# A change to a kernel

A Trainium2 kernel in raw Bass. Each change is traced through the code before it is run; then its result is given, and at the end why.

## The inputs

The reference program's inputs, by name, type and shape:

~~~text
x: float32 [2, 1024, 256]
ctx_1024: float32 [2, 64, 256]
mask_Bx1xSxS2_bk1: bool [2, 1, 1024, 64]
L0_attn_WQ: float32 [16, 16, 256]
L0_attn_WK: float32 [16, 16, 256]
L0_attn_WV: float32 [16, 16, 256]
L0_attn_WO: float32 [16, 256, 16]
L0_xattn_Wq: float32 [256, 256]
L0_xattn_bq: float32 [256]
L0_xattn_Wk: float32 [256, 256]
L0_xattn_bk: float32 [256]
L0_xattn_Wv: float32 [256, 256]
L0_xattn_bv: float32 [256]
L0_xattn_Wo: float32 [256, 256]
L0_xattn_bo: float32 [256]
L0_ffn_input_ids: int32 [2, 128]
L0_ffn_gate_w: float32 [16, 256]
L0_ffn_gate_b: float32 [16]
L0_ffn_w13: float32 [16, 256, 256]
L0_ffn_w2: float32 [16, 256, 128]
L0_ffn_w13_s: float32 [256, 256]
L0_ffn_w2_s: float32 [256, 128]
~~~

## The kernel

This version passes the check below. Parts that the changes do not touch are left out, as marked.

~~~python
from contextlib import ExitStack
import concourse.bass as bass
from concourse import mybir
F32 = mybir.dt.float32
F32R = mybir.dt.float32r
BF16 = mybir.dt.bfloat16
U8 = mybir.dt.uint8
I32 = mybir.dt.int32
U32 = mybir.dt.uint32
ALU = mybir.AluOpType
ACT = mybir.ActivationFunctionType
AX = mybir.AxisListType
P = 128
B, S, D, H, DH = 2, 1024, 256, 16, 16
KC = D // P
T = B * S
NT = T // P
TB = S // P
S2 = 64
E, TOPK, INTER = 16, 4, 128
XR = D + E + TOPK + 1
REGION = T + P
ROWS = E * REGION + (E - 1) * P
NBK = T * TOPK // P + E - 1
XB, XB4 = 8, 4
YB = 16
PASSES = ((0, 0), (0, 1), (1, 0))
ROUTE_SCALE = 2.5
EPS = 1e-5
SCALE = DH ** -0.5
NEG = -1e30
MASKED = -4e15
HG = 4
NG = B * H // HG
GB = H // HG
VW = DH + 1
HS = 32
SPLIT_Q = (0, 1, 2, 0, 1, 0)
SPLIT_K = (0, 0, 0, 1, 1, 2)
KR = len(SPLIT_Q) * DH
KM = KR + 3
CH = 512
NC = S // CH
GROUPS = (4, 4, 4, 4)
NGR = len(GROUPS)
FIRST = [sum(GROUPS[:q]) for q in range(NGR + 1)]
GMAX = max(GROUPS)
CHUNKS_OF = [[c for c in range(T // CH) if FIRST[q] < 4 * c + 4 <= FIRST[q + 1]] for q in range(NGR)]
GROUP_OF = [[q for q in range(NGR) if FIRST[q] < 4 * c + 4 and FIRST[q + 1] > 4 * c] for c in range(T // CH)]
PIECES = 3
EARLY = 3
NB1 = 32
assert -(-(FIRST[EARLY] * P * TOPK - E * (P - 1)) // P) >= NB1
A_JOBS = []
# ... lines 55 to 60 left out
NA = len(A_JOBS)
B_JOBS = [(c, j, pr) for c in range(NC) for j in range((c + 1) * CH // P) for pr in range(2)]
NB = len(B_JOBS)
A_SLOTS = 17
A_BANKS = (1, 7, 0)
NEXT_A = {17: (0,), 18: (1,), 20: (2,), 21: (3, 4), 22: (5,), 23: (6, 7)}
A_HEAD = sum(len(v) for v in NEXT_A.values())
NV = NB // 2
C0 = CH // P
DIAG = [n for n, (c, j, _) in enumerate(B_JOBS) if P * j >= CH * c]
ND = len(DIAG)
R_SLOT = 14
# ... lines 73 to 97 left out
def vector_order(g):
    out = step_order(g)
    if ("M", 0) not in out:
        return out
    m = out.index(("M", 0))
    early = [s for s in out[:m] if s[0] == "A2"]
    return [s for s in out[:m] if s[0] != "A2"] + [out[m]] + early + out[m + 1:]
LAGS = {"S": 0, "T": 2, "V": 4, "N": 4, "P": 5, "O": 5, "Y": 6, "Z": 7, "X": 8, "L": 9, "R": 9, "Q": 10,
        "W": 11, "K": 12, "I": 12}
SHARED_STEPS = (("G", 3, 0), ("G", 4, 1), ("G", 4, 2), ("E", 4, 0), ("G", 5, 3), ("D", 5, 0), ("E", 5, 1), ("D", 6, 1),
# ... lines 108 to 128 left out
        for kind, after, c in SHARED_STEPS:
# ... lines 130 to 132 left out
def block_steps():
    out = []
    for s in range(-5, NBK):
        for kind, b in (("U", s + 3), ("T", s + 5), ("H", s + 2), ("D", s)):
            if 0 <= b < NBK:
                out.append((kind, b))
    return out
def build(nc, a, out, qk_parts, l_dram, slots, sums_of, marks):
    with ExitStack() as ctx:
        def sb(name, shape, dt):
            return ctx.enter_context(nc.sbuf_tensor(name, shape, dt))
        def sem(name):
            return ctx.enter_context(nc.semaphore(name))
        def wait(eng, s, value):
            if not isinstance(value, int) or value > 0:
                eng.wait_ge(s, value)
# ... lines 149 to 161 left out
        qs = stacks[:, 8192:14336].bitcast(BF16).rearrange("p (u h s) -> p u h s", u=3, h=HG)
        ks = stacks[:, 14336:20480].bitcast(BF16).rearrange("p (u h s) -> p u h s", u=3, h=HG)
# ... lines 164 to 210 left out
        def over_w(words):
            used[0] += words
            return w_mem[:, used[0] - words:used[0]]
# ... lines 214 to 223 left out
        ended = lists_mem[:, 27 * E + 1:30 * E + 3]
        bq = sb("b_q", [P, 2], F32)
        bk = sb("b_k", [P, 2], F32)
        gw = sb("gate_w", [P, KC, E], F32)
        gb = sb("gate_b", [P, E], F32)
        identb = sb("ident_b", [P, P], BF16)
        causA = sb("caus_a", [P, P], BF16)
        identf = sb("ident_f", [P, P], F32)
        lsum = sb("l_sum", [P, 3, HG * S // P], F32)
        lrec = sb("l_rec", [P, 3, HG * S // P], F32)
        hm = sb("head_mask", [P, 8], F32)
        half = sb("minus_half", [P, 1], F32)
        nmx = sb("neg_max", [P, NC, HG, TB], F32)
# ... lines 237 to 272 left out
        later = rtop.rearrange("p t e -> p (t e)")[:, XB4 * E:XB4 * (E + TOPK)].rearrange("p (u k) -> p u k", u=XB4)
        place = rtop.rearrange("p t e -> p (t e)")[:, XB4 * (E + TOPK):XB4 * (E + TOPK + 1)]
        rows_part = comb.rearrange("p t e -> p (t e)")[:, 0:3 * E + 1]
        tabrow = picked_mem[0:2, 0:P].bitcast(I32)
        ones = nmx[:].rearrange("p c h i -> p (c h i)").bitcast(BF16)
        slot_base = nm[:].rearrange("p u n -> p (u n)")[:, 0:2 * E].bitcast(BF16)
        earlier = causA
        assert stacks_at == vg_at + 4 * 3072 and temps_at == stacks_at + 4 * 20480
        w13s = nc.alloc_sbuf_tensor_at("w13_split", [P, E, 2, KC * 2 * INTER], F32R, offset=stacks_at)
        w13r = nc.alloc_sbuf_tensor_at("w13_raw", [P, E, 2, KC * 2 * INTER], F32, offset=stacks_at)
        w2s = nc.alloc_sbuf_tensor_at("w2_split", [P, E, 2, D], F32R, offset=stacks_at + 4 * 16384)
        w2r = nc.alloc_sbuf_tensor_at("w2_raw", [P, E, 2, D], F32, offset=stacks_at + 4 * 16384)
        s13 = nc.alloc_sbuf_tensor_at("s13", [P, KC * 2 * INTER], F32, offset=temps_at + 4 * 4096)
# ... lines 286 to 292 left out
        ps = ctx.enter_context(nc.psum_tensor("ps", [P, 8, CH], F32))
        ld_caus, ld_late = sem("ld_caus"), sem("ld_late")
# ... lines 295 to 298 left out
        ld_stack = [sem(f"ld_stack{u}") for u in range(3)]
        stored = [sem(f"parts_stored{u}") for u in range(2)]
        o_scaled = sem("o_scaled")
        m_loaded, out_stored = sem("m_loaded"), sem("out_stored")
        filled = sem("pool_filled")
# ... lines 304 to 338 left out
        block = ctx.enter_context(nc.Block())
        V_BANKS = (6, 7, 6, 7, 6, 2, 3, 4)
        QK = [(b, o, t) for b in range(B) for o in range(2) for t in range(2)]
        NQK, NVJ = len(QK), NT // 2
# ... lines 343 to 358 left out
        XO = x_order()
        BLOCKS = block_steps()
        routed = []
        PADS_AT, LATE_AT, TURN_AT, ADD_AT = 10, 27, 16, 38
        def y_of(c, i):
            return ps[:, c % 2 + 2 * (i // 2), D * (i % 2):D * (i % 2) + D]
        def kept_by(b):
            return (1, b // 4 + 1) if b % 4 == 3 else (0, b + 1 - (b + 1) // 4)
        KV_TILES = (5, 15)
        LN3_BASE = 2 * NT
        ADDS = ((0, 4), (4, 4), (8, 4), (12, 2), (14, 2))
        FINAL8 = NB1 + E
        FINAL12 = (FIRST[3] * P * TOPK + E * (P - 1)) // P
        LINES_AT = {59: 0, 63: 1, 71: 2, 75: 3}
        WARM = 22
        LINE_ADD, LATE_ADD = 60, NBK - 2 * TOPK
        line_homes = ((on_mem[:, 1024:2048], kept_y[0].rearrange("p t d -> p (t d)")),
                      (kept_y[1].rearrange("p t d -> p (t d)"), on_mem[:, 3584:4096], wxo[:].rearrange("p c d -> p (c d)")))
        def lines_at(c, k, u):
            t = ADDS[c][0] + 2 * u
            if c != 2:
                return accb[:, k, t:t + 2, :]
            home, at = (min(k // 2, 1), k % 2) if u == 0 else ((0, k) if k < 2 else (k - 1, 0))
            return line_homes[u][home][:, 2 * D * at:2 * D * at + 2 * D].rearrange("p (t d) -> p t d", t=2)
        STATS_END = [3 * LN3_BASE + sum(2 * n + 1 for _, n in ADDS[:c + 1]) for c in range(len(ADDS))]
        W_TILE, W_LAG = 4, 4
        W_ACT, W_POOL = NT - W_TILE, NT - W_TILE - W_LAG
        SHARED = E
        def raw_of(e):
            return w13r[:, e, 1], w2r[:, e, 1]
        def part_of(e, part):
            return w13s[:, e, part], w2s[:, e, part]
        @block.sync
        def _(sp):
            def load_w(n):
                sp.dma_start(wqkv[:, :, D * n:D * n + D], a["wqkv"][:, :, D * n:D * n + D]).then_inc(ld_w[n], 16)
            def load_x(n):
                sp.dma_start(xT[:, :, CH * n:CH * n + CH], a["xT"][:, :, CH * n:CH * n + CH]).then_inc(ld_x[n], 16)
            load_w(0)
            load_x(0)
            load_x(1)
            load_w(1)
            load_w(2)
            load_x(2)
            load_x(3)
            for dst, name in ((identb, "identb"), (causA, "causA")):
                sp.dma_start(dst[:], a[name]).then_inc(ld_caus, 16)
            def load_stack(g, which=(0, 1)):
                b, o, g2 = g // GB, g % GB // 2, g % 2
                for t in which:
                    dst, split = ((qs, SPLIT_Q), (ks, SPLIT_K))[t]
                    for at, part in enumerate(split):
                        src = qk_parts[t, b, o, part, 64 * g2:64 * g2 + 64, :].rearrange("(h r) n -> r h n", h=HG)
                        sp.dma_start(dst[at * DH:(at + 1) * DH, g % 3], src).then_inc(ld_stack[g % 3], 16)
            def sums(g):
                base = 48 * g
                sp.wait_ge(o_kept, 2 * g + 2)
                sp.dma_start(l_dram[0, g], on[DH * (1 - g % 2):P:HS, g, :]).then_inc(l_moved, 16)
# ... lines 417 to 423 left out
                if g == 0:
                    sp.wait_ge(filled, 8)
                if g >= 2:
                    sp.wait_ge(o_scaled, g - 1)
# ... lines 428 to 430 left out
                                 l_dram[1, g, h].unsqueeze(0).to_broadcast([DH, S])).then_inc(l_spread[g % 2], 16)
            for n, (b, o, t) in enumerate(QK):
                sp.wait_ge(part_c, n + 1)
                sp.dma_start(qk_parts[t, b, o].rearrange("s p n -> p s n"),
                             parts[:, n % 2]).then_inc(stored[n % 2], 16)
                if n == 1:
                    sp.wait_ge(filled, 2)
                    sp.wait_ge(stored[0], 16)
                    load_stack(0, (0,))
                    sp.wait_ge(stored[1], 16)
                    load_stack(0, (1,))
                if n == 4:
                    load_stack(1)
            for g in range(NG):
                sp.wait_ge(m_row, g + 1)
                for s in range(3):
                    n = HG * TB
                    sp.dma_start(qs[KR + s:KR + s + 1, g % 3].rearrange("o h s -> o (h s)"),
                                 mrow[s * n:(s + 1) * n, :]).then_inc(m_loaded, 16)
                if g == 0:
                    sp.wait_ge(stored[0], 16 * 4)
                    sp.wait_ge(stored[1], 16 * 4)
# ... lines 453 to 455 left out
                    for dst, name in ((x, "x"), (wo1, "wo1"), (wxq, "wxq"), (wxk, "wxk"), (wxv, "wxv"),
                                      (wxo, "wxo"), (ctxT, "ctxT"), (bq, "bq"), (bk, "bk"), (bv, "bv"), (bo, "bo"),
                                      (gw, "gw"), (gb, "gb"), (mask_words, "mask"), (identf, "identf"), (hm, "hm")):
                        sp.dma_start(dst if isinstance(dst, bass.AP) else dst[:], a[name]).then_inc(ld_late, 16)
                if g >= 1 and g + 2 < NG:
                    sp.wait_ge(b_ready, NB * g)
# ... lines 462 to 475 left out
            sp.wait_ge(m_row, NG)
            sp.dma_start(earlier[:], a["earlier"]).then_inc(ld_const, 16)
            sp.dma_start(slot_base, a["slot_base"]).then_inc(ld_const, 16)
            sp.wait_ge(o_scaled, NG)
# ... lines 480 to 494 left out
            def load_lines(n):
                if n == 0:
                    sp.wait_ge(moe_y, 4)
                    for u in range(YB):
                        sp.wait_ge(landed[u], 16 * len(range(u, FINAL8, YB)))
                if n >= 2:
                    sp.wait_ge(acc_in, TOPK * (n - 1))
                sp.dma_start(lineb[n % 2][:], sums_of[0:TOPK * T].rearrange("(k p j) d -> p k j d", k=TOPK, p=P)
                             [:, :, 2 * n:2 * n + 2, :]).then_inc(ld_line[n % 2], 16)
# ... lines 504 to 560 left out
            for t in range(NT):
                sp.wait_ge(ln_done, LN3_BASE + t + 1)
                sp.dma_start(out[:, t, :], x[:, t, :]).then_inc(out_stored, 16)
            sp.wait_ge(out_stored, 16 * NT)
        @block.gpsimd
        def _(pool):
            nc.gpsimd.memset(ks[KR:P], 1.0).then_inc(filled, 1)
            pool.wait_ge(filled, 1)
            for r in range(2):
                sums = DH * (1 - r)
                nc.gpsimd.memset(v_pairs[:, :, r, :, sums:sums + DH], 0.0).then_inc(filled, 1)
            pool.wait_ge(filled, 3)
            for r in range(2):
                sums = DH * (1 - r)
                nc.gpsimd.memset(v_pairs[:, :, r, :, sums:sums + 1], 1.0).then_inc(filled, 1)
            nc.gpsimd.memset(nmx[:], 3e38).then_inc(filled, 1)
            nc.gpsimd.memset(half[:], -0.5).then_inc(filled, 1)
            for n in range(NQK):
                pool.wait_ge(part_b, n + 1)
                nc.gpsimd.tensor_tensor(parts[:, n % 2, 2, :], rest[:, n % 2, :], parts[:, n % 2, 1, :],
                                        ALU.subtract).then_inc(part_c, 1)
                g = n - 4
                if 0 <= g < 3:
                    pool.wait_ge(v_kept, NVJ // B)
                    nc.gpsimd.tensor_copy(vg[:, g], v_all[:, 0:TB, HG * g:HG * g + HG, :]).then_inc(vg_ready, 1)
            pool.wait_ge(stored[0], 16 * 4)
            pool.wait_ge(stored[1], 16 * 4)
            pool.wait_ge(part_c, NQK)
            nc.gpsimd.memset(rl, 0.0).then_inc(filled, 1)
            pool.wait_ge(filled, 8)
            zero = nc.gpsimd.to_reg(0.0)
            def cut(g, n):
                pool.wait_ge(b_exp, g * NB + n + 1)
                diag = pt[:, n % 4, :, 0:P]
                nc.gpsimd.affine_select(diag, diag, [[0, 2], [1, P]], ALU.is_ge, zero, base=0,
                                        channel_multiplier=-1).then_inc(b_cut, 1)
            def normalise(g):
                pool.wait_ge(l_spread[g % 2], 64 * (g // 2 + 1))
                nc.gpsimd.tensor_tensor(on[:, g, :], on[:, g, :], rl[:, g % 2, :], ALU.mult).then_inc(o_scaled, 1)
                if g % 2:
                    pool.wait_ge(o_scaled, g + 1)
                    nc.gpsimd.tensor_tensor(on[:, g, :], on[:, g, :], on[:, g - 1, :], ALU.add).then_inc(o_done, 1)
            for g in range(NG):
                for n in DIAG[:2 * C0]:
                    cut(g, n)
                if 1 <= g < NG - 2:
                    n = g + 2
                    pool.wait_ge(pv_done, NV * g)
                    pool.wait_ge(v_kept, NVJ)
                    nc.gpsimd.tensor_copy(vg[:, n % 3], v_all[:, n // GB * TB:n // GB * TB + TB,
                                                             n % GB * HG:n % GB * HG + HG, :]).then_inc(vg_ready, 1)
                if g >= 2:
                    normalise(g - 2)
                for n in DIAG[2 * C0:]:
                    cut(g, n)
            normalise(NG - 2)
            pool.wait_ge(vg_ready, NG)
            pool.wait_ge(pv_done, NV * NG)
            nc.gpsimd.memset(vbd, 0.0).then_inc(filled, 1)
            for d in range(2):
                pool.wait_ge(filled, 9 + d)
                nc.gpsimd.memset(vbd[S2 * d:S2 * d + S2, :, :, VW * d + DH:VW * d + VW], 1.0).then_inc(filled, 1)
            def power(n):
                pool.wait_ge(ln_chain, 3 * n + 3)
                nc.gpsimd.tensor_tensor(rstd[:, n % 4:n % 4 + 1], ve[:, n % 4:n % 4 + 1], half[:],
                                        ALU.pow).then_inc(ln_pow, 1)
            def w_low(e):
                pool.wait_ge(w_hi, 2 * e + 2)
                for raw, high, low in zip(raw_of(e), part_of(e, 0), part_of(e, 1)):
                    nc.gpsimd.tensor_tensor(low, raw, high, ALU.subtract).then_inc(w_lo, 1)
            for t in range(NT):
                power(t)
                if t >= W_TILE + W_LAG:
                    w_low(t - W_TILE - W_LAG)
            pool.wait_ge(xq_ready, 8)
            nc.gpsimd.memset(biased, -3e38).then_inc(filled, 1)
            pool.wait_ge(ld_late, 16 * 16)
            for kind, n in XO:
                if kind == "S" and n < NT:
                    pool.wait_ge(xT_kept, n + 1)
                    nc.gpsimd.tensor_tensor(x[:, n, :], x[:, n, :], bo, ALU.add).then_inc(bo_added, 1)
                if kind == "S" and n % 2 and W_POOL + n // 2 < E:
                    w_low(W_POOL + n // 2)
                if kind == "Y":
                    power(NT + n)
                if kind == "C":
                    q, t, k = n
                    if (t, k) == (FIRST[q], 0):
                        pool.wait_ge(r_index, q + 1)
                        pool.wait_ge(r_comb, q + 1)
                        pool.wait_ge(ln_done, NT + FIRST[q + 1])
                    pool.indirect_dma_start(
                        slots, bass.IndirectOffsetOnAxis(ridx[:, t, k:k + 1].bitcast(U32), 0),
                        xe[:, t, :], None).then_inc(scattered[q], 16)
            for b in range(NBK):
                u, kept = kept_by(b)
                pool.wait_ge(yb_kept[u], kept)
                pool.indirect_dma_start(sums_of, bass.IndirectOffsetOnAxis(idxs[:, b:b + 1].bitcast(U32), 0),
                                        yb[:, b % YB, :], None).then_inc(landed[b % YB], 16)
        @block.scalar
        def _(act):
            def part_a_of(n):
                act.wait_ge(qk_ready, n + 1)
                if n >= 2:
                    act.wait_ge(stored[n % 2], 16 * (n // 2))
                src = ps[:, 2 + 2 * (n % 2):4 + 2 * (n % 2), :].rearrange("p a b -> p (a b)")
                nc.scalar.activation(parts[:, n % 2, 0, :], src, ACT.Copy).then_inc(part_a, 1)
# ... lines 668 to 671 left out
            act.wait_ge(m_T, 1)
            nc.scalar.activation(mrow[:], ps[0:3 * HG * TB, 0, 0:64].bitcast(BF16), ACT.Copy).then_inc(m_row, 1)
            act.wait_ge(stored[0], 16 * 4)
            act.wait_ge(stored[1], 16 * 4)
            act.wait_ge(part_c, NQK)
            def group(g, order):
                for kind, n in order:
                    if kind == "B":
                        c, j, pr = B_JOBS[n]
                        w = CH * (c + 1) - max(CH * c, P * j)
                        act.wait_ge(b_ready, g * NB + n + 1)
                        wait(act, pv_done, g * NV + ((n - 4) // 2 + 1))
                        nc.scalar.activation(pt[:, n % 4, :, 0:w], ps[:, 2 + 2 * (n % 2):4 + 2 * (n % 2), 0:w],
                                             ACT.Exp, scale=SCALE).then_inc(b_exp, 1)
                    if kind in ("O", "Op"):
                        act.wait_ge(pv_done, g * NV + (C0 if kind == "O" else 0))
                        gi = g if kind == "O" else g - 1
                        nc.scalar.activation(on[:, gi, CH * n:CH * n + CH], ps[:, 6, :], ACT.Copy).then_inc(o_kept, 1)
                    if kind == "M":
                        act.wait_ge(m_T, g + 2)
                        wait(act, m_loaded, g * 48 + 48)
                        nc.scalar.activation(mrow[:], ps[0:3 * HG * TB, 0, 0:64].bitcast(BF16),
                                             ACT.Copy).then_inc(m_row, 1)
            for g in range(NG):
                group(g, step_order(g))
            act.wait_ge(pv_done, NG * NV)
            nc.scalar.activation(on[:, NG - 1, CH:S], ps[:, 6, :], ACT.Copy).then_inc(o_kept, 1)
            act.wait_ge(ld_late, 16 * 16)
            act.wait_ge(b_ready, NB * NG)
            def w_high(e):
                act.wait_ge(ld_we[e // 4], 32)
                for raw, high in zip(raw_of(e), part_of(e, 0)):
                    nc.scalar.activation(high, raw, ACT.Copy).then_inc(w_hi, 1)
# ... lines 705 to 718 left out
            def shared(c):
                act.wait_ge(g_ready, c + 1)
                wait(act, h_done, c - 1)
                nc.scalar.activation(sg[:, c % 2, :], ps[:, c % 2, :], ACT.Silu).then_inc(g_silu, 1)
            def move_y(c):
                act.wait_ge(moe_y, c + 1)
                for u in range(2):
                    nc.scalar.activation(kept_y[c - 2][:, 2 * u:2 * u + 2].rearrange("p t d -> p (t d)"),
                                         ps[:, c % 2 + 2 * u, :], ACT.Copy).then_inc(y_moved, 1)
# ... lines 728 to 796 left out
            def take_root(c):
                t, n = ADDS[c]
                act.wait_ge(ln_chain, STATS_END[c])
                nc.scalar.activation(root[:, 0, t:t + n], ve3[:, t:t + n], ACT.Sqrt).then_inc(ln_root, 1)
            def scale_tile(i):
                act.wait_ge(ln_shift, NT + max(c for c in range(len(ADDS)) if ADDS[c][0] <= i) + 1)
                nc.scalar.activation(x[:, i, :], x[:, i, :], ACT.Identity, bias=nmr3[:, i:i + 1],
                                     scale=rstd3[:, i:i + 1]).then_inc(ln_done, 1)
# ... lines 805 to 810 left out
        def _(dve):
            dve.wait_ge(filled, 7)
            def recip(g, slot):
                dve.wait_ge(l_moved, 48 * g + 32)
                nc.vector.reciprocal(lrec[:, slot, :], lsum[:, slot, :]).then_inc(l_recip, 1)
            def group(g, order):
                for kind, n in order:
                    if kind in ("A", "A2"):
                        i, c, w, h0, nh = A_JOBS[n]
                        ga = g + (1 if kind == "A" else 2)
                        dve.wait_ge(a_ready, ga * NA + n + 1)
                        if n == 0:
                            wait(dve, m_chain, ga * 4)
                        nc.vector.tensor_reduce(nmx[:, c, h0:h0 + nh, i],
                                                ps[:, A_BANKS[n % 3], 0:w * nh].rearrange("p (h k) -> p h k", h=nh),
                                                axis=AX.X, op=ALU.max, negate=True).then_inc(a_max, 1)
                    if kind == "R":
                        recip(g - 1, (g - 1) % 3)
                    if kind == "M":
                        base = (g + 1) * 4
                        flat = [nmx[:, c].rearrange("p h i -> p (h i)") for c in range(NC)]
                        dve.wait_ge(a_max, (g + 2) * NA)
                        nc.vector.tensor_tensor(nm[:, 0, :], flat[0], flat[1], ALU.min).then_inc(m_chain, 1)
                        dve.wait_ge(m_chain, base + 1)
                        wait(dve, m_T, g + 1)
                        nc.vector.tensor_copy(mparts[:, 0, :], nm[:, 0, :]).then_inc(m_chain, 1)
                        dve.wait_ge(m_chain, base + 2)
                        nc.vector.tensor_tensor(nm[:, 1, :], nm[:, 0, :], mparts[:, 0, :],
                                                ALU.subtract).then_inc(m_chain, 1)
                        dve.wait_ge(m_chain, base + 3)
                        nc.vector.tensor_copy(mparts[:, 1, :], nm[:, 1, :]).then_inc(m_chain, 1)
                        dve.wait_ge(m_chain, base + 4)
                        nc.vector.tensor_tensor(mparts[:, 2, :], nm[:, 1, :], mparts[:, 1, :],
                                                ALU.subtract).then_inc(m_cut, 1)
# ... lines 845 to 880 left out
            def norm_stats(n, src, t, slot):
                if not isinstance(n, int) or n >= 4:
                    dve.wait_ge(ln_done, n - 3)
                nc.vector.tensor_tensor(x[:, t, :], src, x[:, t, :], ALU.add).then_inc(ln_in, 1)
                dve.wait_ge(ln_in, n + 1)
                nc.vector.bn_stats(st[:, slot, :], x[:, t, :]).then_inc(ln_chain, 1)
                dve.wait_ge(ln_chain, n * 3 + 1)
                nc.vector.bn_aggr(mv[:, slot, :], st[:, slot, :]).then_inc(ln_chain, 1)
                dve.wait_ge(ln_chain, n * 3 + 2)
                nc.vector.tensor_scalar(ve[:, slot:slot + 1], mv[:, slot, 1:2], EPS, None,
                                        ALU.add).then_inc(ln_chain, 1)
            def norm_apply(n, t, slot):
                dve.wait_ge(ln_pow, n + 1)
                nc.vector.tensor_scalar(x[:, t, :], x[:, t, :], mv[:, slot, 0:1], rstd[:, slot:slot + 1],
                                        ALU.subtract, ALU.mult).then_inc(ln_done, 1)
# ... lines 896 to 918 left out
            def link(instruction, n=1):
                instruction.then_inc(r_chain, 1)
                steps[0] += n
                dve.wait_ge(r_chain, steps[0])
            def norm_shift(n, slot):
                dve.wait_ge(ln_pow, n + 1)
                nc.vector.scalar_tensor_tensor(nmr[:, slot:slot + 1], mv[:, slot, 0:1], -1.0, rstd[:, slot:slot + 1],
                                               ALU.mult, ALU.mult).then_inc(ln_shift, 1)
            def route_scores(q):
                tiles = slice(FIRST[q], FIRST[q + 1])
                if q == 0:
                    dve.wait_ge(filled, 12)
                dve.wait_ge(r_kept, q + 1)
                link(nc.vector.tensor_scalar(score[:, tiles], score[:, tiles], 1.0, None, ALU.add))
                link(nc.vector.reciprocal(score[:, tiles], score[:, tiles]))
                link(nc.vector.tensor_tensor(biased[:, tiles, 0:E], score[:, tiles],
                                             gb[:].unsqueeze(1).to_broadcast([P, GROUPS[q], E]), ALU.add))
            def route_pick(q):
                tiles = slice(FIRST[q], FIRST[q + 1])
                end = FIRST[q + 1] - 1
                for t in range(FIRST[q], end):
                    nc.vector.max(top8[:, t, :], biased[:, t, 0:E]).then_inc(r_chain, 1)
                link(nc.vector.max(top8[:, end, :], biased[:, end, 0:E]), GROUPS[q])
                link(nc.vector.memset(top8[:, tiles, TOPK:8], -3e38))
                for t in range(FIRST[q], end):
                    nc.vector.match_replace(picked[:, t, :], top8[:, t, :], biased[:, t, :], 3e38).then_inc(r_chain, 1)
                link(nc.vector.match_replace(picked[:, end, :], top8[:, end, :], biased[:, end, :], 3e38), GROUPS[q])
# ... lines 946 to 985 left out
            ROUND = float(3 * 2 ** 22)
            def blocks_in(out_, counts, shift):
                n = counts.shape[1]
                link(nc.vector.tensor_scalar(scratch[:, 0:n], counts, shift, 1.0 / P, ALU.add, ALU.mult))
                link(nc.vector.tensor_scalar(scratch[:, 0:n], scratch[:, 0:n], ROUND, None, ALU.add))
                link(nc.vector.tensor_scalar(out_, scratch[:, 0:n], -ROUND, None, ALU.add))
            def run_sums(n, shifts, at):
                for i, s in enumerate(shifts):
                    src, dst = running[(at + i) % 2], running[(at + i + 1) % 2]
                    link(nc.vector.tensor_tensor(dst[:, 2 * E:2 * E + n], src[:, 2 * E:2 * E + n],
                                                 src[:, 2 * E - s:2 * E - s + n], ALU.add))
            def bases_of(n, bounds, ends):
                link(nc.vector.tensor_tensor(base_of[:, 0:n], bounds[:, E:E + n], ends, ALU.subtract))
                link(nc.vector.scalar_tensor_tensor(base_of[:, 0:n], base_of[:, 0:n], float(P), erows[:, 0:n],
                                                    ALU.mult, ALU.add))
            def entries_of(n, ends):
                link(nc.vector.tensor_scalar(ended[:, 1:n + 1], ends, bcol, None, ALU.is_le))
            def experts_of(n):
                link(nc.vector.tensor_tensor(scratch[:, 0:n], ended[:, 0:n], ended[:, 1:n + 1], ALU.subtract))
                link(nc.vector.reduce_sum(onehot[:, 0:E], scratch[:, 0:n // E * E].rearrange("p (l e) -> p e l", e=E),
                                          axis=AX.X))
                link(nc.vector.tensor_tensor(index_e, onehot[:, 0:E], eidx, ALU.mult))
            def rows_of(n):
                nc.vector.tensor_tensor(rows_part[:, 0:n], scratch[:, 0:n], base_of[:, 0:n], ALU.mult).then_inc(r_chain, 1)
                link(nc.vector.reduce_sum(bexp, index_e, axis=AX.X), 2)
                link(nc.vector.reduce_sum(brest, rows_part[:, 0:n], axis=AX.X))
            def table_of():
                nc.vector.tensor_scalar(brow, brest, b128, None, ALU.add).then_inc(r_chain, 1)
                nc.vector.tensor_scalar(tabF[:, 0:1], bexp, float(E - 1), None, ALU.min).then_inc(r_chain, 1)
                link(nc.vector.tensor_scalar(tabF[:, 1:2], brest, b128, float(ROWS - P), ALU.add, ALU.min), 3)
# ... lines 1016 to 1071 left out
            def keep_table(blocks, turned):
                nc.vector.tensor_copy(tabrow[:, blocks], turned[:, blocks]).then_inc(tab_in, 1)
            def shared(c):
                dve.wait_ge(g_silu, c + 1)
                wait(dve, moe_y, c - 1)
                nc.vector.tensor_tensor(hT[:, c % 2, :], ps[:, 2 + c % 2, :], sg[:, c % 2, :],
                                        ALU.mult).then_inc(h_done, 1)
            def add_shared(c):
                dve.wait_ge(moe_y, c + 1)
                for q in GROUP_OF[c]:
                    dve.wait_ge(scattered[q], 16 * TOPK * GROUPS[q])
                for i in range(4):
                    t = 4 * c + i
                    nc.vector.tensor_tensor(x[:, t, :], y_of(c, i), x[:, t, :], ALU.add).then_inc(y_added, 1)
# ... lines 1086 to 1130 left out
            def add_kept(t):
                q = max(q for q in range(NGR) if FIRST[q] <= t)
                dve.wait_ge(scattered[q], 16 * TOPK * GROUPS[q])
                dve.wait_ge(y_moved, (t - 8) // 2 + 1)
                nc.vector.tensor_tensor(x[:, t, :], kept_y[t // 4 - 2][:, t % 4, :], x[:, t, :], ALU.add).then_inc(y_added, 1)
            added = [0]
            def add_line(i):
                u, k = i // TOPK, i % TOPK
                dve.wait_ge(ld_line[u % 2], 16 * (u // 2 + 1))
                dve.wait_ge(y_added, 2 * u + 2)
                wait(dve, acc_in, added[0])
                nc.vector.tensor_tensor(x[:, 2 * u:2 * u + 2], x[:, 2 * u:2 * u + 2], lineb[u % 2][:, k], ALU.add)\
                  .then_inc(acc_in, 1)
                added[0] += 1
            def block_weights(g, part):
                if part == 0 and XB4 * g in (0, NB1):
                    blocks = slice(0, NB1) if g == 0 else slice(NB1, NBK + 1)
                    dve.wait_ge(rows_in, 16 if g == 0 else 32)
                    link(nc.vector.tensor_scalar(own[:, blocks], ohb[:, blocks, E], bcol_kept, None, ALU.add))
                n = min(XB4, NBK - XB4 * g)
# ... lines 1151 to 1205 left out
            def add_own(c):
                t, n = ADDS[c]
                dve.wait_ge(y_added, t + n)
                for u in range(n // 2):
                    dve.wait_ge(ld_acc[c][u if c == 2 else 0], 16 * len(line_homes[u]) if c == 2 else 16)
                    dve.wait_ge(acc_in, added[0])
                    nc.vector.tensor_tensor(x[:, t + 2 * u:t + 2 * u + 2], x[:, t + 2 * u:t + 2 * u + 2],
                                            lines_at(c, 0, u), ALU.add).then_inc(acc_in, 1)
                    added[0] += 1
            def add_sums(c):
                t, n = ADDS[c]
                dve.wait_ge(acc_in, added[0])
                dve.wait_ge(acc_sum, c - 1)
                nc.vector.tensor_tensor(x[:, t:t + n].rearrange("p (u t) d -> p u t d", t=2),
                                        x[:, t:t + n].rearrange("p (u t) d -> p u t d", t=2),
                                        ps[:, t // 2:(t + n) // 2, :].rearrange("p u (t d) -> p u t d", t=2),
                                        ALU.add).then_inc(acc_in, 1)
                added[0] += 1
            def block_stats(c):
                t, n = ADDS[c]
                base = STATS_END[c] - 2 * n - 1
                dve.wait_ge(acc_in, added[0])
                for i in range(n):
                    nc.vector.bn_stats(st3[:, t + i, :], x[:, t + i, :]).then_inc(ln_chain, 1)
                for i in range(n):
                    dve.wait_ge(ln_chain, base + i + 1)
                    nc.vector.bn_aggr(mv3[:, t + i, :], st3[:, t + i, :]).then_inc(ln_chain, 1)
                dve.wait_ge(ln_chain, base + 2 * n)
                nc.vector.tensor_scalar(ve3[:, t:t + n], mv3[:, t:t + n, 1], EPS, None, ALU.add).then_inc(ln_chain, 1)
            def block_norm(c):
                t, n = ADDS[c]
                some = slice(t, t + n)
                dve.wait_ge(ln_root, c + 1)
                link(nc.vector.reciprocal(root[:, 1, some], root[:, 0, some]))
                link(nc.vector.tensor_tensor(root[:, 2, some], root[:, 1, some], ve3[:, some], ALU.mult))
                link(nc.vector.scalar_tensor_tensor(root[:, 3, some], root[:, 2, some], -0.5, root[:, 1, some],
                                                    ALU.mult, ALU.mult))
                link(nc.vector.scalar_tensor_tensor(rstd3[:, some], root[:, 3, some], 1.5, root[:, 1, some],
                                                    ALU.add, ALU.mult))
                nc.vector.scalar_tensor_tensor(nmr3[:, some], mv3[:, some, 0], -1.0, rstd3[:, some], ALU.mult, ALU.mult)\
                  .then_inc(ln_shift, 1)
# ... lines 1247 to 1261 left out
        def _(pe):
            def group(g, order):
                u = g % 3
                for kind, n in order:
                    if kind in ("A", "A2"):
                        i, c, w, h0, nh = A_JOBS[n]
                        ga = g + (1 if kind == "A" else 2)
                        ua = ga % 3
                        if n == 0:
                            pe.wait_ge(ld_stack[ua], ga // 3 * 192 + 192)
                        if n == 2:
                            wait(pe, m_row, ga)
                        wait(pe, a_max, ga * NA + (n - 1 if n < 2 else n - 2))
                        diag = P * (i + 1) <= CH * (c + 1)
                        for s in range(nh):
                            last = nc.tensor.matmul(ps[:, A_BANKS[n % 3], w * s:w * s + w],
                                                    qs[0:KR, ua, h0 + s, P * i:P * i + P],
                                                    ks[0:KR, ua, h0 + s, CH * c:CH * c + w],
                                                    start=True, stop=not diag)
                            if diag:
                                last = nc.tensor.matmul(ps[:, A_BANKS[n % 3], w * (s + 1) - P:w * (s + 1)], identb[:], causA[:],
                                                        start=False, stop=True)
                        last.then_inc(a_ready, 1)
                    if kind == "B":
                        c, j, pr = B_JOBS[n]
                        q0 = max(CH * c, P * j)
                        w = CH * (c + 1) - q0
                        if n == 0:
                            pe.wait_ge(m_loaded, g * 48 + 48)
                        wait(pe, b_exp, g * NB + n - 1)
                        for s in range(2):
                            bank = 2 + 2 * (n % 2) + s
                            last = nc.tensor.matmul(ps[:, bank, 0:w], ks[0:KM, u, 2 * pr + s, P * j:P * j + P],
                                                    qs[0:KM, u, 2 * pr + s, q0:q0 + w], start=True, stop=True)
                        last.then_inc(b_ready, 1)
                    if kind in ("V", "Vp"):
                        product(g * NV + (0 if kind == "V" else -NV), g if kind == "V" else g - 1,
                                u if kind == "V" else (g - 1) % 3, n)
                    if kind == "M":
                        pe.wait_ge(m_cut, g + 2)
                        nc.tensor.transpose(ps[0:3 * HG * TB, 0, 0:64].bitcast(BF16),
                                            mparts[:].rearrange("p s n -> p (s n)"), identb[:]).then_inc(m_T, 1)
            def product(base, g, u, p):
                c, j, _ = B_JOBS[2 * p]
# ... lines 1306 to 1312 left out
                if j == 0:
                    wait(pe, o_kept, g * 2 + c)
                for h in range(HG):
                    last = nc.tensor.matmul(ps[HS * h:HS * h + HS, 6, CH - w:CH], vg[:, u, j, h, :],
# ... lines 1317 to 1319 left out
            for kind, n in P1:
                if kind in ("qk0", "qk1"):
                    b, o, t = QK[n]
                    q = int(kind == "qk1")
                    pe.wait_ge(ld_w[t], 16)
                    pe.wait_ge(ld_x[NC * b + q], 16)
                    if n >= 2:
                        pe.wait_ge(resid, n - 1)
# ... lines 1328 to 1334 left out
                elif kind == "v":
                    pe.wait_ge(ld_w[2], 16)
                    pe.wait_ge(ld_x[2 * n * P // CH], 16)
                    before = max([m for m in range(n) if V_BANKS[m] == V_BANKS[n]], default=-1)
                    wait(pe, v_kept, before + 1)
                    if V_BANKS[n] < 6:
                        pe.wait_ge(resid, NQK)
                    for i in range(2):
                        for k in range(KC):
                            last = nc.tensor.matmul(ps[:, V_BANKS[n], D * i:D * i + D],
                                                    xT[:, k, P * (2 * n + i):P * (2 * n + i) + P],
                                                    wqkv[:, k, 2 * D:3 * D], start=(k == 0), stop=(k == KC - 1))
                    last.then_inc(v_ready, 1)
                else:
                    if kind == "A" and n == 0:
                        pe.wait_ge(ld_caus, 16 * 2)
                        pe.wait_ge(v_kept, 4)
                    group(-1, [(kind, n)])
            pe.wait_ge(resid, NQK)
            pe.wait_ge(v_kept, NVJ)
            pe.wait_ge(filled, 7)
            for g in range(NG):
                group(g, step_order(g))
# ... lines 1358 to 1373 left out
            def transpose_x(t, bank):
                for k in range(KC):
                    last = nc.tensor.transpose(ps[:, bank, P * k:P * k + P], x[:, t, P * k:P * k + P], identf[:])
                last.then_inc(xT_ready, 1)
            for t in range(NT + 4):
                if t < NT:
                    if t >= 2:
                        pe.wait_ge(ln_in, t - 1)
                    pe.wait_ge(o_done, (t // TB + 1) * GB // 2)
                    for q in range(GB // 2):
                        pair = on[:, t // TB * GB + 2 * q + 1, P * (t % TB):P * (t % TB) + P]
# ... lines 1385 to 1419 left out
            def down(c):
                pe.wait_ge(h_done, c + 1)
                for i in range(4):
                    last = nc.tensor.matmul(y_of(c, i), hT[:, c % 2, P * i:P * i + P], s2[:], start=(i % 2 == 0),
                                            stop=True, skip_group_check=True)
                last.then_inc(moe_y, 1)
# ... lines 1426 to 1458 left out
            for kind, n in XO:
                if kind == "S":
# ... lines 1461 to 1465 left out
                    nc.tensor.matmul(ps[:, n % 2, :], identb[:], mask[:, t, :].unsqueeze(1).to_broadcast([P, 8, S2]),
                                     start=False, stop=True).then_inc(xs_ready, 1)
                if kind == "T":
                    pe.wait_ge(xp_exp, n + 1)
# ... lines 1470 to 1485 left out
                if kind == "P":
# ... lines 1487 to 1489 left out
                    oT_turned[0] = n + 1
                    wait(pe, r_index, ranked[0])
                    for o in range(2):
                        last = nc.tensor.transpose(ps[:, 5, P * o:P * o + P], ox[:, n % 2, P * o:P * o + P], identf[:])
# ... lines 1494 to 1502 left out
                if kind == "X":
                    pe.wait_ge(ln_done, NT + n + 1)
                    if n >= 1:
                        pe.wait_ge(xT_kept, NT + n)
                        wait(pe, r_kept, logits)
                    tiles = n + 1
                    transpose_x(n, 7)
# ... lines 1510 to 1593 left out
            for c, (t, n) in enumerate(ADDS):
# ... lines 1595 to 1602 left out
                for u in range(2):
                    pe.wait_ge(ld_acc[c][u], 16 * len(line_homes[u]) if c == 2 else 16)
                for u in range(n // 2):
                    for k in (1, 2, 3):
# ... lines 1607 to 1610 left out
def kernel(**inputs):
# ... lines 1612 to 1615 left out
    def chunks(w):
        return w.reshape(KC, P, -1).transpose(1, 0, 2)
    def get(name):
        return np.asarray(inputs[name])
    bf = ml_dtypes.bfloat16
    data = {}
# ... lines 1622 to 1638 left out
    up = np.concatenate([get("L0_ffn_w13"), get("L0_ffn_w13_s")[None]])
    data["w13"] = up.transpose(2, 0, 1).reshape(KC, P, E + 1, 2 * INTER).transpose(1, 2, 0, 3).reshape(P, E + 1, -1)
    data["w2"] = np.concatenate([get("L0_ffn_w2"), get("L0_ffn_w2_s")[None]]).transpose(2, 0, 1)
    row, col = np.arange(P)[:, None], np.arange(P)[None, :]
    data["identf"] = (row == col).astype(np.float32)
    data["identb"] = (row == col).astype(bf)
    data["causA"] = np.where(col > row, NEG, 0.0).astype(bf)
    data["earlier"] = (row < col).astype(bf)
    base = np.zeros((P, 4, E))
    base[0], base[1], base[2] = T * np.arange(E), P * np.arange(E), 1
    data["slot_base"] = base.reshape(P, 4 * E).astype(bf)
    ranges = REGION * np.concatenate([np.arange(E)] * 3 + [[E]])
    data["consts"] = np.concatenate([row, P * row, NT * row + np.arange(NT)[None, :],
# ... lines 1652 to 1658 left out
    for name, v in data.items():
        v = np.ascontiguousarray(v)
        arrays["in_" + name] = v
        aps[name] = nc.dram_tensor("in_" + name, v.shape, mybir.dt.from_np(v.dtype), kind="ExternalInput").ap()
    out = nc.dram_tensor("out_tokens", (P, NT, D), F32, kind="ExternalOutput").ap()
    qk_parts = nc.dram_tensor("qk_parts", (2, B, 2, 3, P, S), BF16, kind="Internal").ap()
    l_dram = nc.dram_tensor("row_sums", (2, NG, HG, S), F32, kind="Internal").ap()
    slots = nc.dram_tensor("expert_slots", (ROWS, XR), F32, kind="Internal").ap()
    sums_of = nc.dram_tensor("expert_outputs", (TOPK * T + (2 * E - 1) * P, D), F32, kind="Internal").ap()
    marks = nc.dram_tensor("block_marks", (NBK + 1, E + 1), F32, kind="Internal").ap()
# ... lines 1669 to 1673 left out
~~~

## The check

Each version is built for the chip and then run in the instruction-level simulator with its race detector on. The run must end, and the outputs must be finite and agree with the reference within bounds. A version can fail by a data race, a semaphore race, a deadlock, NaN or inf, wrong values, a read of memory that it has not written, or a refusal by the build. The simulator fills memory that was never written with NaN and refuses most reads of bytes that still belong to an earlier tile. The race detector takes semaphore waits and drains, with what follows from them, as order. Queue order serves between TensorE's matmuls and transposes, except in the row-tile case below; on another engine it does not order a compute instruction's write after an earlier compute instruction's read, whatever the distance. It also counts as data races, when nothing orders them, two engines on one PSUM bank and 32-partition quadrant, reads included; two matmuls from different row tiles of one tiling mode into one bank and quadrant; and two Pool instructions in which different Q7 cores both read or both write the same 16 partitions, the cores being counted from each operand's start partition. A wait on an engine's compute instruction covers its earlier compute instructions. Most reads of SBUF or PSUM bytes last written under another tensor's name are refused, padding included.

## Change 1, to the kernel above

~~~diff
--- before.py
+++ after.py
@@ -39,6 +39,9 @@
 SPLIT_K = (0, 0, 0, 1, 1, 2)
 KR = len(SPLIT_Q) * DH
 KM = KR + 3
+MROWS = P - KM
+MBLK = -(-P // MROWS)
+MSTEP, MTOP = 48, 126
 CH = 512
 NC = S // CH
 GROUPS = (4, 4, 4, 4)
@@ -401,10 +404,15 @@
             load_w(2)
             load_x(2)
             load_x(3)
-            for dst, name in ((identb, "identb"), (causA, "causA")):
-                sp.dma_start(dst[:], a[name]).then_inc(ld_caus, 16)
+            sp.dma_start(identb[:], a["identb"]).then_inc(ld_caus, 16)
+            def load_mask_rows(u):
+                for dst, name in ((qs, "q_mask"), (ks, "k_mask")):
+                    sp.dma_start(dst[KM:P, u].rearrange("m h s -> m (h s)"), a[name]).then_inc(ld_caus, 16)
+            load_mask_rows(0)
             def load_stack(g, which=(0, 1)):
                 b, o, g2 = g // GB, g % GB // 2, g % 2
+                if 0 in which:
+                    sp.dma_start(qs[KR:KM, g % 3].rearrange("m h s -> m (h s)"), a["no_max"]).then_inc(ld_stack[g % 3], 16)
                 for t in which:
                     dst, split = ((qs, SPLIT_Q), (ks, SPLIT_K))[t]
                     for at, part in enumerate(split):
@@ -440,6 +448,8 @@
                     sp.wait_ge(stored[1], 16)
                     load_stack(0, (1,))
                 if n == 4:
+                    load_mask_rows(1)
+                    load_mask_rows(2)
                     load_stack(1)
             for g in range(NG):
                 sp.wait_ge(m_row, g + 1)
@@ -564,7 +574,7 @@
             sp.wait_ge(out_stored, 16 * NT)
         @block.gpsimd
         def _(pool):
-            nc.gpsimd.memset(ks[KR:P], 1.0).then_inc(filled, 1)
+            nc.gpsimd.memset(ks[KR:KM], 1.0).then_inc(filled, 1)
             pool.wait_ge(filled, 1)
             for r in range(2):
                 sums = DH * (1 - r)
@@ -1267,20 +1277,26 @@
                         i, c, w, h0, nh = A_JOBS[n]
                         ga = g + (1 if kind == "A" else 2)
                         ua = ga % 3
+                        if n == 0 and ga == 1:
+                            pe.wait_ge(ld_caus, 16 * 7)
                         if n == 0:
-                            pe.wait_ge(ld_stack[ua], ga // 3 * 192 + 192)
+                            pe.wait_ge(ld_stack[ua], ga // 3 * 208 + 208)
                         if n == 2:
                             wait(pe, m_row, ga)
                         wait(pe, a_max, ga * NA + (n - 1 if n < 2 else n - 2))
                         diag = P * (i + 1) <= CH * (c + 1)
+                        plain = w - P if diag else w
                         for s in range(nh):
-                            last = nc.tensor.matmul(ps[:, A_BANKS[n % 3], w * s:w * s + w],
-                                                    qs[0:KR, ua, h0 + s, P * i:P * i + P],
-                                                    ks[0:KR, ua, h0 + s, CH * c:CH * c + w],
-                                                    start=True, stop=not diag)
+                            if plain:
+                                last = nc.tensor.matmul(ps[:, A_BANKS[n % 3], w * s:w * s + plain],
+                                                        qs[0:KR, ua, h0 + s, P * i:P * i + P],
+                                                        ks[0:KR, ua, h0 + s, CH * c:CH * c + plain],
+                                                        start=True, stop=True)
                             if diag:
-                                last = nc.tensor.matmul(ps[:, A_BANKS[n % 3], w * (s + 1) - P:w * (s + 1)], identb[:], causA[:],
-                                                        start=False, stop=True)
+                                last = nc.tensor.matmul(ps[:, A_BANKS[n % 3], w * s + plain:w * s + w],
+                                                        qs[:, ua, h0 + s, P * i:P * i + P],
+                                                        ks[:, ua, h0 + s, CH * c + plain:CH * c + w],
+                                                        start=True, stop=True)
                         last.then_inc(a_ready, 1)
                     if kind == "B":
                         c, j, pr = B_JOBS[n]
@@ -1347,7 +1363,7 @@
                     last.then_inc(v_ready, 1)
                 else:
                     if kind == "A" and n == 0:
-                        pe.wait_ge(ld_caus, 16 * 2)
+                        pe.wait_ge(ld_caus, 16 * 3)
                         pe.wait_ge(v_kept, 4)
                     group(-1, [(kind, n)])
             pe.wait_ge(resid, NQK)
@@ -1642,7 +1658,14 @@
     row, col = np.arange(P)[:, None], np.arange(P)[None, :]
     data["identf"] = (row == col).astype(np.float32)
     data["identb"] = (row == col).astype(bf)
-    data["causA"] = np.where(col > row, NEG, 0.0).astype(bf)
+    block, at = np.arange(P) // MBLK, np.arange(P) % MBLK
+    mine = np.arange(MROWS)[:, None] == block[None, :]
+    q_mask = np.where(mine, np.ldexp(1.0, MTOP - MSTEP * at)[None, :], 0.0)
+    k_mask = np.where(mine, -np.ldexp(1.0, MSTEP * at - MTOP)[None, :], 0.0)
+    k_mask = np.where(block[None, :] > np.arange(MROWS)[:, None], -np.ldexp(1.0, MTOP), k_mask)
+    data["q_mask"] = np.tile(q_mask, (1, HG * TB)).astype(bf)
+    data["k_mask"] = np.tile(k_mask, (1, HG * TB)).astype(bf)
+    data["no_max"] = np.zeros((KM - KR, HG * S), bf)
     data["earlier"] = (row < col).astype(bf)
     base = np.zeros((P, 4, E))
     base[0], base[1], base[2] = T * np.arange(E), P * np.arange(E), 1
~~~

### Trace

1. The hunks, in order.
 - Constants: `MROWS = P - KM`, `MBLK`, `MSTEP, MTOP = 48, 126`.
 - Sync: the `causA` load goes. `load_mask_rows(u)` writes rows KM..P of `qs` and `ks`, slot u, counted on `ld_caus`. `load_stack` gains a `no_max` DMA into `qs[KR:KM]`, counted on `ld_stack`.
 - Sync at `n == 4`: mask rows for slots 1 and 2.
 - Pool: the `ks` memset shrinks to rows KR..KM.
 - Tensor, kind A: new wait `ld_caus` 16*7 at ga 1, `ld_stack` count 208, and the masked block becomes one 128-row matmul (banks 1, 7, 0).
 - Tensor, P1: `ld_caus` wait 16*3.
 - Host: `q_mask`, `k_mask`, `no_max` replace `causA`.

2. Shapes. KR = 6*16 = 96, KM = 99, MROWS = 29, and MBLK = ceil(128/29) = 5. Blocks run 0..25, so 26 of 29 rows are used. `q_mask` is (29, 128) tiled by HG*TB = 32 to (29, 4096). `qs[99:128, u]` flattened is 29 x (4*1024), which agrees. `no_max` is (3, 4096) against `qs[96:99]`, which agrees. The exponents fit bf16: q takes 2^126, 2^78, 2^30, 2^-18, 2^-66, and k goes down to -2^-126, the smallest normal.

3. Are the new rows written before they are read? The diagonal matmul reads all 128 rows of `qs` and `ks`. Rows 0..95 come from the stack DMAs, `qs` 96..98 from `no_max`, and `ks` 96..98 from the pool memset. Rows 99..127 come from the mask DMAs. The memset is covered: sync does `sp.wait_ge(filled, 2)` before `load_stack(0, (0,))`, pool passed `pool.wait_ge(filled, 1)` before that increment, and PE waits `ld_stack`. The memset and the mask DMA now touch disjoint partitions, so shrinking it removed what would have been a write race.

4. Stack counts. Each group has 6 + 6 + 1 = 13 DMAs, 208. Group 0 loads in two calls, and `if 0 in which` issues `no_max` only in the first, so 208 holds. ga = 3 waits 1*208+208 = 416 on slot 0. The constant is right.

5. Does `no_max` collide with the maxima rows in the same partitions? Reloading slot (g+2)%3 follows `sp.wait_ge(b_ready, NB * g)`, so group g-1's B matmuls have read `qs[0:KM]`. Those waited for `m_loaded`, so the older DMA has landed as well. The maxima of group g are written after `m_row` g+1, which needs `m_T`, `m_cut` and every `a_max` of that group, hence every A matmul. Both sides are ordered.

6. PSUM. For i = 0, w = 128 and plain = 0, so only the diagonal matmul runs. For i = 1, plain = 128. The two matmuls write disjoint columns of one bank, each with `start=True, stop=True`. The Trainium skill's PSUM page says `first_mm` clears bits over the bank and not data. Nothing accumulates afterwards, so the earlier columns survive. Both tiles start at row 0, on TensorE's own queue.

7. `causA` itself. It remains allocated, and `earlier` is loaded into it after `m_row` NG. No printed matmul reads the old mask, and `identb` keeps its load.

8. The first `ld_caus` wait: can other increments meet it? identb, q_mask and k_mask of slot 0 give 48, and PE waits 48 before A job 0. At `n == 4` sync issues four more DMAs on the same semaphore after only `sp.wait_ge(part_c, 5)`. No printed sync line waits for the first three. The Trainium skill's DMA page warns that DMAs in flight on one semaphore can fill each other's count. The order would hold if P1 places A job 0 ahead of the fifth qk product, because `part_c` 5 hangs on it. The order of P1 lies in lines not printed, so this remains a real but undecided suspicion. The 16*7 wait is the full total and is sound.

9. The mask values, pair by pair, with query at a and key at b in a block.
 - Same block: -2^(126-48a) * 2^(48b-126) = -2^(48(b-a)). A later key gets -2^48 or stronger, the diagonal gets -1, and an earlier key gets -2^-48 or smaller.
 - The -1 on the diagonal only shifts the row maximum estimate that softmax subtracts, and the sum row divides it out.
 - Earlier blocks of keys: the query's only nonzero row is its own block, and k there is 0. Correct.

10. Later blocks of keys: `k_mask` holds `-np.ldexp(1.0, MTOP)` = -2^126 in every row below the key's block. The product with the query's own row is -2^(126-48a+126):
 - a = 0: -2^252.
 - a = 1: -2^204.
 - a = 2: -2^156.
 - a = 3: -2^108.
 - a = 4: -2^60.
 fp32 ends just under 2^128. Query 0 against key 5 therefore gives -2^252, which overflows to -inf in the FP32 accumulation. All rows with a of 0, 1 or 2 overflow wherever a later block exists, in the first diagonal job as in the last.

11. Does that -inf become NaN or reach an output? The other 28 mask rows contribute finite times zero, and there is no opposite infinity, so no NaN arises. `tensor_reduce` with max sees the finite diagonal key in the same job, so `nmx` stays finite and so do `nm` and `mparts`. B reads only `qs[0:KM]`, so the mask rows never enter the exponentials. The infinity stays in the PSUM score tile that the vector engine reads. The replaced mask was -1e30 (finite), and other sentinels are 3e38 and -3e38, also finite.

12. Weighing. The overflow is certain on every schedule: it appears in the first diagonal score job, long before any output, as an infinity on the way. Arithmetic alone would absorb it. The shared `ld_caus` count of step 8 comes second, since it depends on the unprinted order of P1. Stack counts, lifetimes and PSUM columns close. The forecast is a failure by inf in the masked scores, with the semaphore count as the alternative. A pass would need the infinity to be tolerated and the P1 order to be favourable.

Verdict before the run: it produces NaN or inf (chance of passing: 27 in 100).

### Result

The version produced NaN or inf.

~~~text
NonfiniteError: ps has 19200 nonfinite elements, 29.296875%
~~~

## Trying a fix

Step 10 found the overflow in `ps`. Its later blocks give 4725 infinities per head; step 9's same-block powers 2^144 and 2^192 add 75. Four heads make 19200. A repair must bound both, yet mask with the weakest query; `MSTEP`, `MTOP` and the later-block exponent must change together.

~~~diff
--- before.py
+++ after.py
@@ -42,5 +42,5 @@
 MROWS = P - KM
 MBLK = -(-P // MROWS)
-MSTEP, MTOP = 48, 126
+MSTEP, MTOP = 24, 48
 CH = 512
 NC = S // CH
@@ -449,4 +449,5 @@
                     load_stack(0, (1,))
                 if n == 4:
+                    sp.wait_ge(ld_caus, 16 * 3)
                     load_mask_rows(1)
                     load_mask_rows(2)
@@ -1663,5 +1664,5 @@
     q_mask = np.where(mine, np.ldexp(1.0, MTOP - MSTEP * at)[None, :], 0.0)
     k_mask = np.where(mine, -np.ldexp(1.0, MSTEP * at - MTOP)[None, :], 0.0)
-    k_mask = np.where(block[None, :] > np.arange(MROWS)[:, None], -np.ldexp(1.0, MTOP), k_mask)
+    k_mask = np.where(block[None, :] > np.arange(MROWS)[:, None], -np.ldexp(1.0, MSTEP * MBLK - MTOP), k_mask)
     data["q_mask"] = np.tile(q_mask, (1, HG * TB)).astype(bf)
     data["k_mask"] = np.tile(k_mask, (1, HG * TB)).astype(bf)
~~~

Same-block later keys now get -2^24 to -2^96, later blocks -2^24 to -2^120, the diagonal -1; all are finite and exact in bf16. The weaker mask must still dominate raw scores, which is likely. The added wait closes step 8's doubt: the four later increments follow the three counted ones, whatever P1's order, and it cannot deadlock, since those loads depend on nothing. A hidden fault in left-out lines is the remaining risk. Chance of passing: 85 in 100.

The patched version passed the check.

The run confirms that finite mask products pass; the patched version was not run on a chip. The patch cures the overflow and keeps the one-matmul masked block. The cause's "must change together" is false for `MTOP`: with `MSTEP` at 24 and the new exponent, `MTOP` cancels, and 126 would also fit. The added `sp.wait_ge(ld_caus, 16 * 3)` was not tested alone and may be more order than needed.

## Why change 1 failed

Every product of a `q_mask` and a `k_mask` entry that meets in the matmul must stay below 2^128, where fp32 ends. Within a block the exponent is `MSTEP` times the distance; for a later block it is the sum of the two tables' exponents. Before the change, `identb` times `causA` added only 0 or `NEG`, -1e30, to a score.

By the code, each row's maximum still sees its finite diagonal key, and B reads only `qs[0:KM]`, so -inf would be absorbed. Harm on a chip is not shown.

The trace in hindsight. The forecast was right. Step 10 decided it: its 2^252, 2^204 and 2^156 recount correctly.

Step 9 closed too soon: "A later key gets -2^48 or stronger" ends in "Correct", but at a distance of 3 or 4 positions inside one block the product is -2^144 or -2^192, also infinite.

Step 5 rests on the reload call, which is left out. Step 6's i = 0, w = 128 rests on the left-out `A_JOBS`.

Step 8's shared `ld_caus` count is ordered in the patched version: sync waits for the first three loads before it issues the other four. The runs shown do not settle whether the suspicion was real.

To carry over. When a mask is built as a product of two power-of-two tables, add the exponents for every pair of positions, inside a block as well as across blocks, and keep the largest sum below 128 and the smallest masking one large enough to outweigh the scores. Check this even if a later max would absorb the infinity, since this checker refuses it in PSUM.
